# Layer pipeline: order of the query/key turns, their copies and the last hidden chunk, and the score products' waits on those copies

A Trainium2 kernel in raw Bass, reviewed for correctness before it was run.

## The reference

~~~python
import numpy as np
import jax
import jax.numpy as jnp
def _softmax(x, axis=-1):
    return jax.nn.softmax(x, axis=axis)
def _gelu(x):
    return jax.nn.gelu(x, approximate=True)
def _silu(x):
    return jax.nn.silu(x)
def _sigmoid(x):
    return jax.nn.sigmoid(x)
def _layernorm(x, axis=-1, eps=1e-05):
    m = jnp.mean(x, axis=axis, keepdims=True)
    v = jnp.var(x, axis=axis, keepdims=True)
    return (x - m) / jnp.sqrt(v + eps)
def _scatter_add(tgt, idx, src, axis=0):
    return tgt.at[idx].add(src)
def _segment_sum(src, seg, n):
    return jax.ops.segment_sum(src, seg, n)
kernel_name = 'mk_xattn_ffn_d1_seqx_r4_8a6e81'
def setup_inputs(seed: int=0):
    np.random.seed(seed)
    _w = jnp.asarray
    def _rec_inputs():
        import jax
        import jax.numpy as jnp
        _rk = jax.random.key(seed)
        x = -0.000125 + 0.9999 * jax.random.normal(jax.random.fold_in(_rk, 1), (16, 256, 256), jnp.float32)
        _lenS = 256 - jax.random.randint(jax.random.fold_in(_rk, 7), (16,), 0, max(1, 256 // 4) + 1, jnp.int32)
        _lenS2 = 77 - jax.random.randint(jax.random.fold_in(_rk, 8), (16,), 0, max(1, 77 // 4) + 1, jnp.int32)
        _ctx_768P = jax.random.normal(jax.random.fold_in(_rk, 11), (16, 16, 192), jnp.float32)
        _ctx_768c = jax.random.dirichlet(jax.random.fold_in(_rk, 511), 0.3 * jnp.ones((16,), jnp.float32), (16, 77))
        _ctx_768t = jnp.einsum('bsk,bkd->bsd', _ctx_768c, _ctx_768P)
        _ctx_768t = _ctx_768t * jax.lax.rsqrt(jnp.mean(jnp.square(_ctx_768t)) + 1e-12) * 0.953939
        ctx_768 = 0.00272024 + 0.999456 * (_ctx_768t + 0.3 * jax.random.normal(jax.random.fold_in(_rk, 611), (16, 77, 192), jnp.float32))
        return (x, ctx_768)
    x, ctx_768 = _rec_inputs()
    def _L0_xattn_setup():
        import jax, jax.numpy as jnp
        import numpy as np
        QUERY_DIM = 256
        CONTEXT_DIM = 192
        HEADS = 8
        DIM_HEAD = 64
        INNER = HEADS * DIM_HEAD
        key = jax.random.key(seed)
        ks = jax.random.split(key, 7)
        B, S, L = (8, 1024, 77)
        x = jax.random.normal(ks[0], (B, S, QUERY_DIM), dtype=jnp.float32)
        context = jax.random.normal(ks[1], (B, L, CONTEXT_DIM), dtype=jnp.float32)
        Wq = jax.random.normal(ks[2], (QUERY_DIM, INNER), dtype=jnp.float32) * QUERY_DIM ** (-0.5)
        Wk = jax.random.normal(ks[3], (CONTEXT_DIM, INNER), dtype=jnp.float32) * CONTEXT_DIM ** (-0.5)
        Wv = jax.random.normal(ks[4], (CONTEXT_DIM, INNER), dtype=jnp.float32) * CONTEXT_DIM ** (-0.5)
        Wo = jax.random.normal(ks[5], (INNER, QUERY_DIM), dtype=jnp.float32) * INNER ** (-0.5)
        bo = jax.random.normal(ks[6], (QUERY_DIM,), dtype=jnp.float32) * 0.01
        return {'x': x, 'context': context, 'Wq': Wq, 'Wk': Wk, 'Wv': Wv, 'Wo': Wo, 'bo': bo}
    _L0_xattn_all = _L0_xattn_setup()
    _L0_xattn_in = {k: v for k, v in _L0_xattn_all.items() if k in ('Wq', 'Wk', 'Wv', 'Wo', 'bo')}
    del _L0_xattn_all
    def _L0_ffn_setup():
        import jax, jax.numpy as jnp
        import numpy as np
        DIM = 256
        DEPTH = 2
        HEADS = 8
        DIM_HEAD = 64
        WINDOW = 128
        INNER = HEADS * DIM_HEAD
        HID = int(DIM * 4 * 2 / 3)
        B, N = (2, 2048)
        QK_SCALE = 8.0
        def shift_token(t):
            t1, t2 = jnp.split(t, 2, axis=-1)
            t2 = jnp.pad(t2, ((0, 0), (1, 0), (0, 0)))[:, :-1]
            return jnp.concatenate([t1, t2], axis=-1)
        def l2norm(t):
            return t / jnp.clip(jnp.linalg.norm(t, axis=-1, keepdims=True), 1e-12)
        def rotate_half(x):
            x1, x2 = jnp.split(x, 2, axis=-1)
            return jnp.concatenate([-x2, x1], axis=-1)
        def rotary_xpos(q, k):
            n = q.shape[-2]
            half_idx = jnp.arange(0, DIM_HEAD, 2, dtype=jnp.float32)
            inv_freq = 1.0 / 10000.0 ** (half_idx / DIM_HEAD)
            t = jnp.arange(n, dtype=jnp.float32)
            freqs = t[:, None] * inv_freq[None, :]
            freqs = jnp.concatenate([freqs, freqs], axis=-1)
            base = (half_idx + 0.4 * DIM_HEAD) / (1.4 * DIM_HEAD)
            power = (t - n // 2) / float(WINDOW // 2)
            scale = base[None, :] ** power[:, None]
            scale = jnp.concatenate([scale, scale], axis=-1)
            cos, sin = (jnp.cos(freqs), jnp.sin(freqs))
            q = q * cos * scale + rotate_half(q) * sin * scale
            k = k * cos / scale + rotate_half(k) * sin / scale
            return (q, k)
        def local_attention(q, k, v):
            b, h, n, d = q.shape
            w = n // WINDOW
            bq = q.reshape(b, h, w, WINDOW, d) * QK_SCALE
            bk = k.reshape(b, h, w, WINDOW, d)
            bv = v.reshape(b, h, w, WINDOW, d)
            def look_around(t):
                p = jnp.pad(t, ((0, 0), (0, 0), (1, 0), (0, 0), (0, 0)))
                return jnp.concatenate([p[:, :, :w], p[:, :, 1:]], axis=3)
            bk, bv = (look_around(bk), look_around(bv))
            bt = jnp.arange(n).reshape(w, WINDOW)
            btp = jnp.pad(bt, ((1, 0), (0, 0)), constant_values=-1)
            btk = jnp.concatenate([btp[:w], btp[1:]], axis=1)
            sim = jnp.einsum('bhwid,bhwjd->bhwij', bq, bk)
            i = bt[:, :, None]
            j = btk[:, None, :]
            mask = (i < j) | (i > j + WINDOW) | (j == -1)
            sim = jnp.where(mask, -jnp.finfo(sim.dtype).max, sim)
            attn = jax.nn.softmax(sim, axis=-1)
            out = jnp.einsum('bhwij,bhwjd->bhwid', attn, bv)
            return out.reshape(b, h, n, d)
        def _layer(x, wqkv, qs, ksc, wo, lg, lb, w1, b1, w2, b2):
            b, n, _ = x.shape
            h = shift_token(x)
            qkv = h @ wqkv
            q, k, v = jnp.split(qkv, 3, axis=-1)
            to_heads = lambda t: t.reshape(b, n, HEADS, DIM_HEAD).transpose(0, 2, 1, 3)
            q, k, v = (to_heads(q), to_heads(k), to_heads(v))
            q = l2norm(q) * qs
            k = l2norm(k) * ksc
            q, k = rotary_xpos(q, k)
            o = local_attention(q, k, v)
            o = o.transpose(0, 2, 1, 3).reshape(b, n, INNER)
            x = x + o @ wo
            h = shift_token(x)
            mu = h.mean(-1, keepdims=True)
            var = h.var(-1, keepdims=True)
            h = (h - mu) / jnp.sqrt(var + 1e-05) * lg + lb
            h = h @ w1 + b1
            a, g = jnp.split(h, 2, axis=-1)
            h = a * jax.nn.gelu(g, approximate=False)
            x = x + h @ w2 + b2
            return x
        key = jax.random.key(seed)
        ks = jax.random.split(key, 6)
        return {'x': jax.random.normal(ks[0], (B, N, DIM), jnp.float32), 'wqkv': jax.random.normal(ks[1], (DEPTH, DIM, 3 * INNER), jnp.float32) * 0.02, 'q_scale': jnp.ones((DEPTH, DIM_HEAD), jnp.float32), 'k_scale': jnp.ones((DEPTH, DIM_HEAD), jnp.float32), 'wo': jax.random.normal(ks[2], (DEPTH, INNER, DIM), jnp.float32) * 0.02, 'ln_g': jnp.ones((DEPTH, DIM), jnp.float32), 'ln_b': jnp.zeros((DEPTH, DIM), jnp.float32), 'w1': jax.random.normal(ks[3], (DEPTH, DIM, 2 * HID), jnp.float32) * 0.02, 'b1': jnp.zeros((DEPTH, 2 * HID), jnp.float32), 'w2': jax.random.normal(ks[4], (DEPTH, HID, DIM), jnp.float32) * 0.02, 'b2': jnp.zeros((DEPTH, DIM), jnp.float32)}
    _L0_ffn_all = _L0_ffn_setup()
    _L0_ffn_in = {k: v for k, v in _L0_ffn_all.items() if k in ('wqkv', 'q_scale', 'k_scale', 'wo', 'ln_g', 'ln_b', 'w1', 'b1', 'w2', 'b2')}
    del _L0_ffn_all
    return {'x': x, 'ctx_768': ctx_768, 'L0_xattn_Wq': _L0_xattn_in['Wq'], 'L0_xattn_Wk': _L0_xattn_in['Wk'], 'L0_xattn_Wv': _L0_xattn_in['Wv'], 'L0_xattn_Wo': _L0_xattn_in['Wo'], 'L0_xattn_bo': _L0_xattn_in['bo'], 'L0_ffn_wqkv': _L0_ffn_in['wqkv'], 'L0_ffn_q_scale': _L0_ffn_in['q_scale'], 'L0_ffn_k_scale': _L0_ffn_in['k_scale'], 'L0_ffn_wo': _L0_ffn_in['wo'], 'L0_ffn_ln_g': _L0_ffn_in['ln_g'], 'L0_ffn_ln_b': _L0_ffn_in['ln_b'], 'L0_ffn_w1': _L0_ffn_in['w1'], 'L0_ffn_b1': _L0_ffn_in['b1'], 'L0_ffn_w2': _L0_ffn_in['w2'], 'L0_ffn_b2': _L0_ffn_in['b2']}
def reference(x, ctx_768, L0_xattn_Wq, L0_xattn_Wk, L0_xattn_Wv, L0_xattn_Wo, L0_xattn_bo, L0_ffn_wqkv, L0_ffn_q_scale, L0_ffn_k_scale, L0_ffn_wo, L0_ffn_ln_g, L0_ffn_ln_b, L0_ffn_w1, L0_ffn_b1, L0_ffn_w2, L0_ffn_b2):
    import jax
    import jax.numpy as jnp
    def _L0_xattn_ref(x, context, Wq, Wk, Wv, Wo, bo):
        import jax, jax.numpy as jnp
        import numpy as np
        QUERY_DIM = 256
        CONTEXT_DIM = 192
        HEADS = 8
        DIM_HEAD = 64
        INNER = HEADS * DIM_HEAD
        B, S, _ = x.shape
        L = context.shape[1]
        scale = DIM_HEAD ** (-0.5)
        q = (x @ Wq).reshape(B, S, HEADS, DIM_HEAD).transpose(0, 2, 1, 3)
        k = (context @ Wk).reshape(B, L, HEADS, DIM_HEAD).transpose(0, 2, 1, 3)
        v = (context @ Wv).reshape(B, L, HEADS, DIM_HEAD).transpose(0, 2, 1, 3)
        attn = jnp.einsum('bhsd,bhld->bhsl', q, k) * scale
        attn = jax.nn.softmax(attn, axis=-1)
        out = jnp.einsum('bhsl,bhld->bhsd', attn, v)
        out = out.transpose(0, 2, 1, 3).reshape(B, S, INNER)
        return out @ Wo + bo
    def _L0_ffn_ref(x, wqkv, q_scale, k_scale, wo, ln_g, ln_b, w1, b1, w2, b2):
        import jax, jax.numpy as jnp
        import numpy as np
        DIM = 256
        DEPTH = 2
        HEADS = 8
        DIM_HEAD = 64
        WINDOW = 128
        INNER = HEADS * DIM_HEAD
        HID = int(DIM * 4 * 2 / 3)
        B, N = (2, 2048)
        QK_SCALE = 8.0
        def shift_token(t):
            t1, t2 = jnp.split(t, 2, axis=-1)
            t2 = jnp.pad(t2, ((0, 0), (1, 0), (0, 0)))[:, :-1]
            return jnp.concatenate([t1, t2], axis=-1)
        def l2norm(t):
            return t / jnp.clip(jnp.linalg.norm(t, axis=-1, keepdims=True), 1e-12)
        def rotate_half(x):
            x1, x2 = jnp.split(x, 2, axis=-1)
            return jnp.concatenate([-x2, x1], axis=-1)
        def rotary_xpos(q, k):
            n = q.shape[-2]
            half_idx = jnp.arange(0, DIM_HEAD, 2, dtype=jnp.float32)
            inv_freq = 1.0 / 10000.0 ** (half_idx / DIM_HEAD)
            t = jnp.arange(n, dtype=jnp.float32)
            freqs = t[:, None] * inv_freq[None, :]
            freqs = jnp.concatenate([freqs, freqs], axis=-1)
            base = (half_idx + 0.4 * DIM_HEAD) / (1.4 * DIM_HEAD)
            power = (t - n // 2) / float(WINDOW // 2)
            scale = base[None, :] ** power[:, None]
            scale = jnp.concatenate([scale, scale], axis=-1)
            cos, sin = (jnp.cos(freqs), jnp.sin(freqs))
            q = q * cos * scale + rotate_half(q) * sin * scale
            k = k * cos / scale + rotate_half(k) * sin / scale
            return (q, k)
        def local_attention(q, k, v):
            b, h, n, d = q.shape
            w = n // WINDOW
            bq = q.reshape(b, h, w, WINDOW, d) * QK_SCALE
            bk = k.reshape(b, h, w, WINDOW, d)
            bv = v.reshape(b, h, w, WINDOW, d)
            def look_around(t):
                p = jnp.pad(t, ((0, 0), (0, 0), (1, 0), (0, 0), (0, 0)))
                return jnp.concatenate([p[:, :, :w], p[:, :, 1:]], axis=3)
            bk, bv = (look_around(bk), look_around(bv))
            bt = jnp.arange(n).reshape(w, WINDOW)
            btp = jnp.pad(bt, ((1, 0), (0, 0)), constant_values=-1)
            btk = jnp.concatenate([btp[:w], btp[1:]], axis=1)
            sim = jnp.einsum('bhwid,bhwjd->bhwij', bq, bk)
            i = bt[:, :, None]
            j = btk[:, None, :]
            mask = (i < j) | (i > j + WINDOW) | (j == -1)
            sim = jnp.where(mask, -jnp.finfo(sim.dtype).max, sim)
            attn = jax.nn.softmax(sim, axis=-1)
            out = jnp.einsum('bhwij,bhwjd->bhwid', attn, bv)
            return out.reshape(b, h, n, d)
        def _layer(x, wqkv, qs, ksc, wo, lg, lb, w1, b1, w2, b2):
            b, n, _ = x.shape
            h = shift_token(x)
            qkv = h @ wqkv
            q, k, v = jnp.split(qkv, 3, axis=-1)
            to_heads = lambda t: t.reshape(b, n, HEADS, DIM_HEAD).transpose(0, 2, 1, 3)
            q, k, v = (to_heads(q), to_heads(k), to_heads(v))
            q = l2norm(q) * qs
            k = l2norm(k) * ksc
            q, k = rotary_xpos(q, k)
            o = local_attention(q, k, v)
            o = o.transpose(0, 2, 1, 3).reshape(b, n, INNER)
            x = x + o @ wo
            h = shift_token(x)
            mu = h.mean(-1, keepdims=True)
            var = h.var(-1, keepdims=True)
            h = (h - mu) / jnp.sqrt(var + 1e-05) * lg + lb
            h = h @ w1 + b1
            a, g = jnp.split(h, 2, axis=-1)
            h = a * jax.nn.gelu(g, approximate=False)
            x = x + h @ w2 + b2
            return x
        for l in range(DEPTH):
            x = _layer(x, wqkv[l], q_scale[l], k_scale[l], wo[l], ln_g[l], ln_b[l], w1[l], b1[l], w2[l], b2[l])
        return x
    x = x + _L0_xattn_ref(_layernorm(x, axis=-1), ctx_768, L0_xattn_Wq, L0_xattn_Wk, L0_xattn_Wv, L0_xattn_Wo, L0_xattn_bo)
    x = x + _L0_ffn_ref(_layernorm(x, axis=-1), L0_ffn_wqkv, L0_ffn_q_scale, L0_ffn_k_scale, L0_ffn_wo, L0_ffn_ln_g, L0_ffn_ln_b, L0_ffn_w1, L0_ffn_b1, L0_ffn_w2, L0_ffn_b2)
    return x
_drawn_inputs = setup_inputs
def setup_inputs(seed=0):
    import zlib
    import numpy as np
    out = dict(_drawn_inputs(seed))
    spreads = {'L0_ffn_q_scale': (1.0, 0.6),
     'L0_ffn_k_scale': (1.0, 0.6),
     'L0_ffn_ln_g': (1.0, 0.6),
     'L0_ffn_ln_b': (0.0, 0.8),
     'L0_ffn_b1': (0.0, 0.8),
     'L0_ffn_b2': (0.0, 0.1)}
    factors = {'L0_xattn_bo': 6.165}
    for name, (base, spread) in spreads.items():
        noise = np.random.default_rng([zlib.crc32(name.encode()), seed]).standard_normal(out[name].shape)
        drawn = base * np.exp(spread * noise) if base else spread * noise
        out[name] = jnp.asarray(drawn.astype(out[name].dtype))
    for name, factor in factors.items():
        out[name] = (out[name] * factor).astype(out[name].dtype)
    return out
~~~

## The kernel before

This version passed the check below.

Parts that the change does not touch are left out, as marked.

~~~python
from contextlib import ExitStack
import numpy as np
import concourse.bass as bass
from concourse import mybir
F32 = mybir.dt.float32
F32R = mybir.dt.float32r
ALU = mybir.AluOpType
ACT = mybir.ActivationFunctionType
AX = mybir.AxisListType
P = 128
SEQS, T, D = 16, 256, 256
NT = T // P
KC = D // P
HEADS, DH = 8, 64
INNER = HEADS * DH
IC = INNER // P
CTX, CD = 77, 192
LAYERS = 2
ITEMS = LAYERS * SEQS
HID = int(D * 4 * 2 / 3)
FC = -(-HID // P)
TAIL = HID - (FC - 1) * P
TAIL_G = 64
W1C = 2 * (FC - 1) + 1
QKV = 3 * INNER
EPS = 1e-5
NORM_MIN_SQ = 1e-24
QK_SCALE = 8.0
WINDOW = 128
MASKED = -1e30
FAR = 3e38
UNITS = 6
XUNITS = 4
SHIFT_PIECES = [(0, 112), (112, 15)]
GROUP = 4
GROUPS = SEQS // GROUP
GCTX = GROUP * CTX
WEIGHT = {name: n + 1 for n, name in enumerate(
# ... lines 39 to 71 left out
def build(nc, x, ctx_in, xwq, xwk, xwv, xwo, xbo, wqkv, qsc, ksc, wo, lng, lnb, w1, b1, w2, b2, rope, mask, ident, out):
    ctx = ExitStack()
    with ctx:
        def sb(name, shape, dt=F32, where=ctx):
            return where.enter_context(nc.sbuf_tensor(name, shape, dt))
        def sem(name):
            return ctx.enter_context(nc.semaphore(name))
        y_dram = nc.dram_tensor("y_state", (SEQS, P, NT, D), F32, kind="Internal").ap()
        x1_dram = nc.dram_tensor("x1_state", (SEQS, P, NT, D), F32, kind="Internal").ap()
        pb = ctx.enter_context(nc.psum_tensor("pb", [P, 8, 512], F32))
# ... lines 82 to 110 left out
        X = ExitStack()
# ... lines 112 to 141 left out
        L = ctx.enter_context(ExitStack())
# ... lines 143 to 208 left out
        pool_sum, pool_qk = sem("pool_sum"), sem("pool_qk")
        pe_qkt, act_qkt = sem("pe_qkt"), sem("act_qkt")
        pe_s, dve_max, act_exp, dve_rec, dve_pn = sem("pe_s"), sem("dve_max"), sem("act_exp"), sem("dve_rec"), sem("dve_pn")
        pe_pt, act_pt, pe_av, act_ohi, dve_olo = sem("pe_pt"), sem("act_pt"), sem("pe_av"), sem("act_ohi"), sem("dve_olo")
# ... lines 213 to 217 left out
        CONSTS = 0
# ... lines 219 to 254 left out
        LAST_CHUNKS = [0, 1, FC - 1] + list(range(2, FC - 1))
# ... lines 256 to 264 left out
        QKV_PLACE = {(0, 1): 1, (0, 0): 2, (0, 2): 3, (1, 0): 4, (1, 1): 5, (1, 2): 6}
        PHYS = [0, 1, 2, 3, 7, 4, 6, 5]
        W1_BANK = [6, 0, 1, 2, 4, 0]
        GL_PLACE = [m % 3 for m in range(FC)]
        S_BANK = [2, 7, 3, 4, 5, 6]
        PT_BANK = {0: 5, 1: 7, 4: 4, 5: 7}
        PT_BANKS = slice(4, 6)
        QT_BANKS = [slice(3, 5), slice(5, 7)]
        QKV_BANK = {(0, 0): 0, (0, 1): 1, (0, 2): 2, (1, 0): 2, (1, 1): 3, (1, 2): 4}
        WEIGHED = [1, 1, 3, 3, 2, 2]
        QKV_NEXT = (1, 0, 2)
        FIRST_BANK = {(0, 0): 4, (0, 1): 5, (0, 2): 2, (1, 0): 2, (1, 1): 3, (1, 2): 4}
# ... lines 277 to 294 left out
        def _(sp):
# ... lines 296 to 315 left out
            def load_consts():
# ... lines 317 to 333 left out
                CONSTS = 16 * len(consts)
# ... lines 335 to 436 left out
        def _(pe):
# ... lines 438 to 539 left out
            FIRST_KEYS = [2, 3, 1, 6]
# ... lines 541 to 583 left out
                if next_keys(a):
                    x_keys(*next_keys(a), 6)
                if b is not None:
                    if g == SEQS:
                        project(0, None, None, None, 0, 0)
                        pe.wait_ge(x_exp, at(b, XUNITS, XUNITS))
                        project(0, None, None, None, 0, 2)
                    x_probs(b, 2)
                    x_probs(b, 3)
                    if g == SEQS:
                        project(0, None, None, None, 1, 0)
                        project(0, None, None, None, 1, 1)
                if a is not None and a < SEQS - 1:
                    x_turn(a + 1)
                if b is not None:
                    if next_keys(a):
                        pe.wait_ge(x_ck, IC + a)
                    if a is not None:
                        pe.wait_ge(x_cv, at(a, 1, 1))
                    for t in range(NT):
                        x_values(b, was, t)
            def project(a, b, c, d, t, part):
                if t == 0 and isinstance(a, int) and a == SEQS:
                    pe.wait_ge(w_lo, WEIGHT["qkv"[part] + "1"])
                if (t, part) == (0, 1):
                    pe.wait_ge(act_xhi, at(a, 1, 1))
                    pe.wait_ge(dve_xlo, at(a, 1, 1))
                    if d is not None:
                        pe.wait_ge(dve_hg, at(d, FC, 3))
                    elif isinstance(a, int) and a == 1:
                        pe.wait_ge(x_res1, SEQS)
                elif is_first(a):
                    if (t, part) == (1, 0):
                        pe.wait_ge(act_v, 1)
                    elif (t, part) == (1, 2):
                        pe.wait_ge(dve_rope, 1)
                elif (t, part) == (0, 0):
                    if d is not None:
                        pe.wait_ge(dve_hg, at(d, FC, FC))
                elif (t, part) == (0, 2):
                    pe.wait_ge(dve_max, at(b, UNITS, 1))
                elif (t, part) == (1, 0):
                    pe.wait_ge(act_v, at(a, NT, 1))
                elif (t, part) == (1, 1):
                    if c is not None:
                        pe.wait_ge(act_h, at(c, KC, KC))
                    else:
                        pe.wait_ge(dve_max, at(b, UNITS, 3))
                else:
                    pe.wait_ge(dve_max, at(b, UNITS, 4))
                cols = slice(part * INNER, part * INNER + INNER)
                mm = split_product(bank(qkv_bank(a, t, part)), [(xt_hi[:, k * T + t * P:k * T + t * P + P],
                                                                 xt_lo[:, k * T + t * P:k * T + t * P + P],
                                                                 wqkv_hi[:, k, cols], wqkv_lo[:, k, cols]) for k in range(KC)])
                mm.then_inc(pe_qkv, 1)
            def turn_h(b, c):
                pe.wait_ge(dve_h, at(c, 1, 1))
                if b is not None:
                    pe.wait_ge(dve_max, at(b, UNITS, 3))
                for k in range(KC):
                    for t in range(NT):
                        mm = pe.transpose(pb[:, PHYS[3], k * T + t * P:k * T + t * P + P], h_n[:, t, k * P:k * P + P], id_f)
                mm.then_inc(pe_ht, 1)
            def hidden(a, b, c, m):
                if isinstance(c, int) and c == SEQS and m % 2 == 0:
                    pe.wait_ge(w11_lo, m // 2 + 1)
                if place(c, m) == 0:
                    pe.wait_ge(dve_hhi, at(c, 1, 1))
                    pe.wait_ge(dve_hlo, at(c, 1, 1))
                    if b is not None:
                        pe.wait_ge(dve_max, at(b, UNITS, UNITS))
                if m == 1 and a is not None:
                    pe.wait_ge(dve_rope, at(a, NT, 1))
                if m == 3 and a is not None:
                    pe.wait_ge(dve_rope, at(a, NT, NT))
                elif m == 3 and b is not None:
                    pe.wait_ge(dve_max, at(b, UNITS, 1))
                if gates_of(c, m, W1_BANK):
                    pe.wait_ge(dve_hg, at(c, FC, gates_of(c, m, W1_BANK)))
                for part in range(2 if m < FC - 1 else 1):
                    n = 2 * m + part
                    mm = split_product(pb[:, PHYS[W1_BANK[m]], part * T:part * T + T],
                                       [(w1_hi[:, k, n], w1_lo[:, k, n], h_hi[:, k], h_lo[:, k]) for k in range(KC)])
                mm.then_inc(pe_w1, 1)
            def scores(a, b, c, d, j):
                if j == 0:
                    pe.wait_ge(act_qkt, at(b, 4, 4))
                elif j == 1 and d is not None:
                    pe.wait_ge(dve_hg, at(d, FC, 5))
                elif j == 1 and is_first(b):
                    pe.wait_ge(act_v, NT)
                elif j == 2 and c is not None:
                    pe.wait_ge(dve_x1, at(c, 1, 1))
                win1 = j < 2
                keys = T if win1 else P
                q_cols = slice(P, T) if win1 else slice(0, P)
                heads = 512 // keys
                pe.sem_inc(scores_go, 1)
                for k in range(heads):
                    for u in (2 * j, 2 * j + 1):
                        h = heads_of(u)[k]
                        ch, r = h // 2, (h % 2) * DH
                        for rows in (slice(0, DH), slice(DH, P)):
                            mm = pe.matmul(pb[rows, PHYS[S_BANK[u]], k * keys:k * keys + keys],
                                           qk_t[r:r + DH, 0, ch, q_cols.start + rows.start:q_cols.start + rows.stop],
                                           qk_t[r:r + DH, 1, ch, 0:keys], start=True, stop=True)
                        if k == heads - 1:
                            mm.then_inc(pe_s, 1)
            def turn_p(a, b, d, u):
                pe.wait_ge(dve_pn, at(b, UNITS, u + 1))
                if u == 0:
                    pe.wait_ge(dve_max, at(b, UNITS, 5))
                elif u == 1 and d is not None:
                    pe.wait_ge(dve_x2, at(d, 1, 1))
                elif u == 4 and a is not None:
                    pe.wait_ge(act_v, at(a, NT, NT))
                elif u == 5:
                    pe.wait_ge(act_pt, at(b, UNITS, 4))
                for k in range(4):
                    mm = pe.transpose(pb[:, PHYS[PT_BANK[u]], k * P:k * P + P], p_t[:, u, k * P:k * P + P], id_f)
                mm.then_inc(pe_pt, 1)
            def turn_p_two(a, b, d, u):
                pe.wait_ge(dve_pn, at(b, UNITS, u + 2))
                if u == 0:
                    pe.wait_ge(dve_max, at(b, UNITS, 5))
                    if d is not None:
                        pe.wait_ge(dve_x2, at(d, 1, 1))
                elif u == 2:
                    pe.wait_ge(act_pt, at(b, UNITS, 2))
                else:
                    pe.wait_ge(act_pt, at(b, UNITS, 4))
                pe.sem_inc(halves_go, 1)
                for i in range(2):
                    for k in range(4):
                        mm = half_turn(PT_BANKS, (4 * i + k) * DH,
                                          lambda rows: p_t[rows, u + i, k * P:k * P + P])
                    mm.then_inc(pe_pt, 1)
            def weigh_late(a, b, c, par, half):
                if half == 0:
                    pe.wait_ge(act_pt, at(b, UNITS, 2))
                    pe.wait_ge(act_v, at(b, NT, NT))
                    if c is not None:
                        pe.wait_ge(dve_hg, at(c, FC, 1))
                for k in range(2):
                    for t in range(NT):
                        for u in (2 * half, 2 * half + 1):
                            h = heads_of(u)[k]
                            r, col = (h % 2) * DH, (h // 2 % 2) * T + P
                            mm = pe.matmul(pb[r:r + DH, PHYS[6 + half], col:col + P], v_t[:, par, t, h * DH:h * DH + DH],
                                           p_t[:, u, (2 * k + t) * P:(2 * k + t) * P + P],
                                           start=(t == 0), stop=(t == NT - 1))
                mm.then_inc(pe_av, 1)
            def weigh_early(b, par):
                pe.wait_ge(act_pt, at(b, UNITS, UNITS))
                for k in range(4):
                    for u in (4, 5):
                        h = heads_of(u)[k]
                        r, col = (h % 2) * DH, (h // 2 % 2) * T
                        mm = pe.matmul(pb[r:r + DH, PHYS[6 + h // 4], col:col + P], v_t[:, par, 0, h * DH:h * DH + DH],
                                       p_t[:, u, k * P:k * P + P], start=True, stop=True)
                mm.then_inc(pe_av, 1)
            def feed(b, c, d, k):
                if k == 0:
                    if b is not None:
                        pe.wait_ge(dve_max, at(b, UNITS, 2))
                    elif c is not None:
                        pe.wait_ge(dve_olo, at(c, 2, 2))
                if isinstance(d, int) and d == SEQS and k % 3 == 0:
                    pe.wait_ge(w21_lo, k // 3 + 1)
                pe.wait_ge(dve_hghi, at(d, FC, place(d, k) + 1))
                pe.wait_ge(pool_hglo, at(d, FC, place(d, k) + 1))
                if k == FC - 1:
                    pe.wait_ge(tail_load, at(d, 32, 32))
# ... lines 757 to 780 left out
            def turn_next(a):
                pe.wait_ge(dve_rope, at(a, NT, NT))
                turn_x(plus(a, 1))
            def turn_qk(a, b, c, half):
                if half == 0:
                    pe.wait_ge(pool_qk, at(a, NT, NT))
# ... lines 787 to 801 left out
            def run_l(g, layer=None):
# ... lines 803 to 818 left out
                    scores(a, b, c, d, 0)
                    scores(a, b, c, d, 1)
                    scores(a, b, c, d, 2)
                    feed(b, c, d, 0)
                    feed(b, c, d, 1)
                    feed(b, c, d, 2)
                    turn_h(b, c)
                    feed(b, c, d, 3)
                    feed(b, c, d, 4)
                    turn_p(a, b, d, 0)
                    feed(b, c, d, 5)
                    idle_products(4, 1)
                    turn_p(a, b, d, 1)
                    hidden(a, b, c, 0)
                    turn_p_two(a, b, d, 2)
                    hidden(a, b, c, 1)
                    turn_p(a, b, d, 4)
                    turn_p(a, b, d, 5)
                    weigh_late(a, b, c, was, 0)
                    weigh_early(b, was)
                    weigh_late(a, b, c, was, 1)
                    out_product(b, 0)
                    out_product(b, 1)
                    hidden(a, b, c, 2)
                    hidden(a, b, c, 3)
                    hidden(a, b, c, 4)
                    hidden(a, b, c, 5)
                    return
                if a is not None and not is_first(a):
                    project(a, b, c, d, 0, 1)
                if b is not None:
                    scores(a, b, c, d, 0)
                    scores(a, b, c, d, 1)
                    scores(a, b, c, d, 2)
                if a is not None and not is_first(a):
                    project(a, b, c, d, 0, 0)
                if d is not None:
                    feed(b, c, d, 0)
                    feed(b, c, d, 1)
                if c is not None:
                    turn_h(b, c)
                if a is not None and not is_first(a):
                    project(a, b, c, d, 0, 2)
                if d is not None:
                    feed(b, c, d, 2)
                    feed(b, c, d, 3)
                    feed(b, c, d, 4)
                if b is not None:
                    turn_p(a, b, d, 0)
                if a is not None and not is_first(a):
                    project(a, b, c, d, 1, 0)
                if d is not None:
                    feed(b, c, d, 5)
                if a is not None and not is_first(a):
                    project(a, b, c, d, 1, 1)
                    project(a, b, c, d, 1, 2)
                if b is not None:
                    turn_p(a, b, d, 1)
                if c is not None:
                    hidden(a, b, c, 0)
                    hidden(a, b, c, 1)
                if b is not None:
                    turn_p_two(a, b, d, 2)
                    turn_p(a, b, d, 4)
                if c is not None:
                    hidden(a, b, c, 2)
                if b is not None:
                    turn_p(a, b, d, 5)
                if b is not None:
                    weigh_late(a, b, c, was, 0)
                    weigh_early(b, was)
                    weigh_late(a, b, c, was, 1)
                if c is not None:
                    hidden(a, b, c, 3)
                if has_next(a):
                    turn_next(a)
                if is_first(a):
                    idle_products(42, 7)
                if b is not None:
                    out_product(b, 0)
                    out_product(b, 1)
                if c is not None:
                    hidden(a, b, c, 4)
                if a is not None:
                    turn_qk(a, b, c, 0)
                if c is not None:
                    hidden(a, b, c, 5)
                if a is not None:
                    turn_qk(a, b, c, 1)
            def between(g):
                pass
            x_iterations(run_x)
            l_iterations(pe, run_l, between)
        @block.scalar
        def _(act):
            def split_hi(name, src, dst):
                nc.scalar.activation(dst, src, ACT.Copy).then_inc(w_hi, 1)
            def layer_weights(g):
                if g == 2:
                    act.wait_ge(raw_b_in, 32)
                    split_hi("wo0", raw_b[:, 0:IC * D].rearrange("p (c n) -> p c n", c=IC), wo_hi[:])
                if g == 3:
                    split_hi("w20", raw_b[:, IC * D:].rearrange("p (c n) -> p c n", c=FC), w2_hi[:])
                if 4 <= g < 7:
                    act.wait_ge(raw_a_in, 32)
                    cols = slice((g - 4) * INNER, (g - 3) * INNER)
                    split_hi("qkv"[g - 4] + "0", raw_a[:].rearrange("p (c n) -> p c n", c=KC)[:, :, cols], wqkv_hi[:, :, cols])
                if 8 <= g < 11:
                    act.wait_ge(raw_a_in, 48)
                    chunks = slice((g - 8) * 4, min((g - 7) * 4, W1C))
                    split_hi("w10" + "abc"[g - 8], raw_a[:, 0:KC * W1C * P].rearrange(
                        "p (c m n) -> p c m n", c=KC, n=P)[:, :, chunks], w1_hi[:, :, chunks])
            def c_round(group):
                act.wait_ge(c_load, 16 * (group + 1))
                if group >= 2:
                    act.wait_ge(x_pv, GROUP * (group - 1))
                nc.scalar.activation(c_hi[:, group % 2], c_raw[:], ACT.Copy).then_inc(c_rounded, 1)
            def x_turned(a):
                act.wait_ge(x_tr, at(a, 1, 1))
                nc.scalar.activation(xn_hi[:].rearrange("p c t -> p (c t)"), pb[:, PHYS[4]], ACT.Copy).then_inc(x_thi, 1)
            def copy_keys(group, c, b):
                act.wait_ge(x_pk, IC * group + c + 1)
                nc.scalar.activation(xk_t[:, group % 2, c], pb[:, PHYS[b], 0:GCTX], ACT.Copy).then_inc(x_ck, 1)
            def x_exps(b, u):
                act.wait_ge(x_max, at(b, XUNITS, u + 1))
                if later(b):
                    act.wait_ge(x_ptr, at(plus(b, -1), XUNITS, u + 1))
                for k in range(4):
                    e = nc.scalar.activation(x_p[:, u, k, :], pb[:, PHYS[2 + u % 2], k * P:k * P + CTX], ACT.Exp,
                                             bias=x_nm[:, u, k:k + 1], scale=1.0, accum_out=x_sum[:, u, k:k + 1])
                e.then_inc(x_exp, 1)
            def x_probs_copy(b, u):
                act.wait_ge(x_ptr, at(b, XUNITS, u + 1))
                nc.scalar.activation(x_pt[0:CTX, u].rearrange("p k n -> p (k n)"), pb[0:CTX, PHYS[u % 2]],
                                     ACT.Copy).then_inc(x_ptc, 1)
            def x_queries_copy(a, par, half):
                act.wait_ge(x_pq, at(a, 2, half + 1))
                nc.scalar.activation(xq_t[:, par, 2 * half:2 * half + 2].rearrange("p c t -> p (c t)"), pb[:, PHYS[4 + half]],
                                     ACT.Copy, scale=DH ** -0.5).then_inc(x_cq, 1)
            def x_values_copy(a, par):
                act.wait_ge(x_pv, at(a, 1, 1))
                nc.scalar.activation(x_v[0:CTX, par], pb[0:CTX, PHYS[7]], ACT.Copy).then_inc(x_cv, 1)
            def run_x(g):
                a, b, d, par = x_roles(g)
                if g == 0:
                    act.wait_ge(xq_in, 16)
                    split_hi("xq", raw_a[:, 0:KC * INNER].rearrange("p (c n) -> p c n", c=KC), xq_hi[:])
                    x_turned(0)
                    act.wait_ge(xk_in, 16)
                    split_hi("xk", xk_raw, xk_hi[:])
                    c_round(0)
                    act.wait_ge(xv_in, 16)
                    split_hi("xv", xv_raw, xv_hi[:])
                    x_queries_copy(0, 0, 0)
                    x_queries_copy(0, 0, 1)
                    for c in range(IC):
                        copy_keys(0, c, (2, 3, 1, 6)[c])
                    x_turned(1)
                    x_values_copy(0, 0)
                    return
                if b is not None:
                    x_exps(b, 0)
                    x_exps(b, 1)
                if a is not None:
                    x_queries_copy(a, par, 0)
                if g == 1:
                    c_round(1)
                    act.wait_ge(raw_a_in, 16)
                    split_hi("xo", raw_a[:, KC * INNER:KC * INNER + IC * D].rearrange("p (c n) -> p c n", c=IC), xo_hi[:])
                layer_weights(g)
                if g in (GROUP, 2 * GROUP):
                    c_round(g // GROUP + 1)
                if g == SEQS:
                    x_hi(0)
# ... lines 993 to 1028 left out
            def square(a, t, part):
                act.wait_ge(pe_qkv, at(a, 6, QKV_PLACE[t, part]))
                if (t, part) == (1, 0):
                    act.wait_ge(dve_ss, at(a, NT, 1))
                elif (t, part) == (0, 1) and later(a):
                    act.wait_ge(dve_ss, at(plus(a, -1), NT, NT))
                nc.scalar.activation(qk_sq[:, part * INNER:part * INNER + INNER], pb[:, PHYS[qkv_bank(a, t, part)]], ACT.Square).then_inc(act_sq, 1)
# ... lines 1036 to 1044 left out
            def gelu(c, m, layer):
                ly = layer_of(c, layer)
                act.wait_ge(pe_w1, at(c, FC, place(c, m) + 1))
                if gates_of(c, m, GL_PLACE):
                    act.wait_ge(dve_hg, at(c, FC, gates_of(c, m, GL_PLACE)))
                elif later(c):
                    act.wait_ge(dve_hg, at(c, FC, place(c, m) - 2))
                w = W1_BANK[m]
# ... lines 1053 to 1065 left out
                act.wait_ge(pe_pt, at(b, UNITS, u + 1))
                nc.scalar.activation(p_t[:, u], pb[:, PHYS[PT_BANK[u]]], ACT.Copy).then_inc(act_pt, 1)
            def exps(b, j):
                heads = 2 if j < 4 else 4
                keys = 512 // heads
                act.wait_ge(dve_max, at(b, UNITS, j + 1))
                for k in range(heads):
                    pu = p_t[:, j, k * keys:k * keys + keys]
                    e = nc.scalar.activation(pu, pu, ACT.Exp, bias=s_nm[:, j, k:k + 1], scale=-1.0,
                                             accum_out=s_sum[:, j, k:k + 1])
                e.then_inc(act_exp, 1)
            def out_hi(b, k):
                act.wait_ge(pe_av, at(b, 3, 2 + k))
                nc.scalar.activation(o_hi[:, 2 * k:2 * k + 2].rearrange("p c t -> p (c t)"), pb[:, PHYS[6 + k]],
                                     ACT.Copy).then_inc(act_ohi, 1)
            def copy_qk(a, k):
                act.wait_ge(pe_qkt, at(a, 2, k // 2 + 1))
                col = k % 2 * T
                nc.scalar.activation(qk_t[:, k // 2, 2 * (k % 2):2 * (k % 2) + 2].rearrange("p c (t h n) -> p h (c t) n", t=NT, h=2),
                                     pb[:, QT_BANKS[k // 2], col:col + T].rearrange("p h (m n) -> p h m n", n=DH),
                                     ACT.Copy).then_inc(act_qkt, 1)
            def next_weights(g, m):
                if not isinstance(g, int):
                    return
                if g == SEQS - 1 and m < 3:
                    act.wait_ge(raw_a_in, 64)
                    act.wait_ge(pe_qkv, 6 * SEQS)
                    cols = slice(QKV_NEXT[m] * INNER, QKV_NEXT[m] * INNER + INNER)
                    split_hi("qkv"[QKV_NEXT[m]] + "1", raw_a[:].rearrange("p (c n) -> p c n", c=KC)[:, :, cols], wqkv_hi[:, :, cols])
                if g == SEQS + 2 and m == 0:
                    act.wait_ge(pe_w2, SEQS)
                    split_hi("w21", raw_b[:, IC * D:].rearrange("p (c n) -> p c n", c=FC), w2_hi[:])
            def run_l(g, layer=None):
                a, b, c, d, par = l_roles(g)
                if a is not None and not is_first(a):
                    square(a, 0, 1)
                if b is not None:
                    exps(b, 0)
                    exps(b, 1)
                if a is not None and not is_first(a):
                    square(a, 0, 0)
                if c is not None:
                    scale_h(c, layer)
                if b is not None:
                    exps(b, 2)
                if a is not None and not is_first(a):
                    copy_v(a, 0, par)
                if b is not None:
                    exps(b, 3)
                    exps(b, 4)
                    probs_copy(b, 0)
                if a is not None and not is_first(a):
                    square(a, 1, 0)
                    square(a, 1, 1)
                if b is not None:
                    exps(b, 5)
                    probs_copy(b, 1)
                if a is not None and not is_first(a):
                    copy_v(a, 1, par)
                if isinstance(g, int) and g == ITEMS + 1:
                    for m in gate_chunks(c):
                        gelu(c, m, layer)
                    return
                if c is not None:
                    gelu(c, 0, layer)
                if b is not None:
                    probs_copy_two(b, 2)
                    probs_copy(b, 4)
                    probs_copy(b, 5)
                    out_hi(b, 0)
                if c is not None:
                    gelu(c, 1, layer)
                if b is not None:
                    out_hi(b, 1)
                if has_next(a):
                    x_hi(plus(a, 1))
                if c is not None:
                    gelu(c, 2, layer)
                    next_weights(g, 0)
                    gelu(c, 3, layer)
                    next_weights(g, 1)
                    gelu(c, 4, layer)
                if a is not None:
                    copy_qk(a, 0)
                    copy_qk(a, 1)
                if c is not None:
                    gelu(c, 5, layer)
                    next_weights(g, 2)
                if a is not None:
                    copy_qk(a, 2)
                    copy_qk(a, 3)
            def between(g):
                if g == SEQS + 1:
                    act.wait_ge(raw_b_in, 64)
                    act.wait_ge(pe_wo, SEQS)
                    split_hi("wo1", raw_b[:, 0:IC * D].rearrange("p (c n) -> p c n", c=IC), wo_hi[:])
                elif g == SEQS + 2:
                    act.wait_ge(raw_a_in, 80)
                    act.wait_ge(pe_w1, FC * SEQS)
                    for k in range(3):
                        chunks = slice(4 * k, min(4 * k + 4, W1C))
                        split_hi("w11" + "abc"[k], raw_a[:, 0:KC * W1C * P].rearrange(
                            "p (c m n) -> p c m n", c=KC, n=P)[:, :, chunks], w1_hi[:, :, chunks])
            x_iterations(run_x)
            l_iterations(act, run_l, between)
        @block.vector
        def _(dve):
            def split_lo(name, src, hi, lo):
                dve.wait_ge(w_hi, WEIGHT[name])
                nc.vector.tensor_tensor(lo, src, hi.bitcast(F32), ALU.subtract).then_inc(w_lo, 1)
            def aggregate(mean_var, stats, s_stats, s_out, n):
                dve.wait_ge(s_stats, at(n, 1, 1))
                dve.sem_inc(stats_seen, 1)
                for t in range(NT):
                    e = nc.vector.bn_aggr(mean_var[:, t], stats[:, t])
                e.then_inc(s_out, 1)
            def x_lo(n):
                dve.wait_ge(act_xhi, at(n, 1, 1))
                nc.vector.tensor_tensor(shifted(xt_lo), pb[:, PHYS[xt_bank(n)]].rearrange("p (c t) -> p c t", c=KC),
                                        shifted(xt_hi).bitcast(F32), ALU.subtract).then_inc(dve_xlo, 1)
            def x_stats(a, par):
                dve.wait_ge(x_load[par], of_parity(a))
                for t in range(NT):
                    e = nc.vector.bn_stats(x_st[:, 0, t], x_in[:, par, t])
                e.then_inc(x_bst, 1)
            def x_normed(a, par):
                dve.wait_ge(x_rst, at(a, 1, 1))
                dve.wait_ge(x_bmv, at(a, 1, 1))
                if later(a):
                    dve.wait_ge(x_tr, at(plus(a, -1), 1, 1))
                for t in range(NT):
                    e = nc.vector.tensor_scalar(xn[:, t], x_in[:, par, t], x_mv[:, 0, t, 0:1], x_rs[:, 0, t:t + 1],
                                                ALU.subtract, ALU.mult)
                e.then_inc(x_norm, 1)
            def x_turned_lo(a):
                dve.wait_ge(x_thi, at(a, 1, 1))
                nc.vector.tensor_tensor(xn_lo[:].rearrange("p c t -> p (c t)"), pb[:, PHYS[4]],
                                        xn_hi[:].rearrange("p c t -> p (c t)").bitcast(F32),
                                        ALU.subtract).then_inc(x_tlo, 1)
            def x_maxes(b, u):
                dve.wait_ge(x_s, at(b, XUNITS, u + 1))
                nc.vector.tensor_reduce(x_nm[:, u], pb[:, PHYS[2 + u % 2]].rearrange("p (k n) -> p k n", k=4)[:, :, 0:CTX],
                                        AX.X, ALU.max, negate=True).then_inc(x_max, 1)
            def x_inverse_sums(b, u):
                dve.wait_ge(x_exp, at(b, XUNITS, u + 1))
                nc.vector.reciprocal(x_inv[:, u], x_sum[:, u]).then_inc(x_rec, 1)
            def x_norm_probs(b, u):
                dve.wait_ge(x_rec, at(b, XUNITS, u + 1))
                nc.vector.tensor_tensor(x_p[:, u], x_p[:, u], x_inv[:, u].unsqueeze(2).broadcast_to([P, 4, CTX]),
                                        ALU.mult).then_inc(x_pn, 1)
            def layer_weights(g):
                if g == 2:
                    split_lo("wo0", raw_b[:, 0:IC * D].rearrange("p (c n) -> p c n", c=IC), wo_hi[:], wo_lo[:])
                if g == 3:
                    split_lo("w20", raw_b[:, IC * D:].rearrange("p (c n) -> p c n", c=FC), w2_hi[:], w2_lo[:])
                if 4 <= g < 7:
                    cols = slice((g - 4) * INNER, (g - 3) * INNER)
                    split_lo("qkv"[g - 4] + "0", raw_a[:].rearrange("p (c n) -> p c n", c=KC)[:, :, cols],
                             wqkv_hi[:, :, cols], wqkv_lo[:, :, cols])
                if 8 <= g < 11:
                    chunks = slice((g - 8) * 4, min((g - 7) * 4, W1C))
                    split_lo("w10" + "abc"[g - 8], raw_a[:, 0:KC * W1C * P].rearrange(
                        "p (c m n) -> p c m n", c=KC, n=P)[:, :, chunks], w1_hi[:, :, chunks], w1_lo[:, :, chunks])
                if g == 12:
                    dve.wait_ge(const_in, CONSTS)
                    for layer in range(LAYERS):
                        for j, tab in enumerate((cos_t, sin_t)):
                            nc.vector.tensor_tensor(
                                tab[:, layer].rearrange("p t j d -> p t (j d)"),
                                rope_raw[:, j].rearrange("p t j d -> p t (j d)"),
                                sc_t[:, layer, j].rearrange("p j d -> p (j d)").unsqueeze(1).broadcast_to([P, NT, 2 * DH]),
                                ALU.mult).then_inc(const_made, 1)
            def c_rests(group):
                u = group % 2
                dve.wait_ge(c_rounded, group + 1)
                nc.vector.tensor_tensor(c_lo[:, u], c_raw[:, 0], c_hi[:, u, 0].bitcast(F32), ALU.subtract)
# ... lines 1242 to 1687 left out
def kernel(x, ctx_768, L0_xattn_Wq, L0_xattn_Wk, L0_xattn_Wv, L0_xattn_Wo, L0_xattn_bo, L0_ffn_wqkv, L0_ffn_q_scale,
# ... lines 1689 to 1730 left out
    for name, a in arrays.items():
        arrays[name] = a = np.ascontiguousarray(a)
        args.append(nc.dram_tensor(name, a.shape, mybir.dt.from_np(a.dtype), kind="ExternalInput").ap())
    args.append(nc.dram_tensor("out", (SEQS, T, D), F32, kind="ExternalOutput").ap())
# ... lines 1735 to 1738 left out
~~~

## The change

The change brings the transposed queries and keys of the next item into SBUF earlier. TensorE runs both `turn_qk` halves back to back before `hidden(a, b, c, 5)`, and ScalarE runs all four `copy_qk` steps before the last `gelu`. The first score group then starts once the queries and the first half of the key chunks have been copied, and the second group waits for the fourth copy. The aim is to shorten the path from the turns to the scores at each iteration boundary.

~~~diff
--- before.py
+++ after.py
@@ -665,11 +665,11 @@
                     mm = split_product(pb[:, PHYS[W1_BANK[m]], part * T:part * T + T],
                                        [(w1_hi[:, k, n], w1_lo[:, k, n], h_hi[:, k], h_lo[:, k]) for k in range(KC)])
                 mm.then_inc(pe_w1, 1)
             def scores(a, b, c, d, j):
-                if j == 0:
-                    pe.wait_ge(act_qkt, at(b, 4, 4))
-                elif j == 1 and d is not None:
+                if j < 2:
+                    pe.wait_ge(act_qkt, at(b, 4, 3 + j))
+                if j == 1 and d is not None:
                     pe.wait_ge(dve_hg, at(d, FC, 5))
                 elif j == 1 and is_first(b):
                     pe.wait_ge(act_v, NT)
                 elif j == 2 and c is not None:
@@ -900,12 +900,11 @@
                 if c is not None:
                     hidden(a, b, c, 4)
                 if a is not None:
                     turn_qk(a, b, c, 0)
+                    turn_qk(a, b, c, 1)
                 if c is not None:
                     hidden(a, b, c, 5)
-                if a is not None:
-                    turn_qk(a, b, c, 1)
             def between(g):
                 pass
             x_iterations(run_x)
             l_iterations(pe, run_l, between)
@@ -1147,14 +1146,13 @@
                     gelu(c, 4, layer)
                 if a is not None:
                     copy_qk(a, 0)
                     copy_qk(a, 1)
+                    copy_qk(a, 2)
+                    copy_qk(a, 3)
                 if c is not None:
                     gelu(c, 5, layer)
                     next_weights(g, 2)
-                if a is not None:
-                    copy_qk(a, 2)
-                    copy_qk(a, 3)
             def between(g):
                 if g == SEQS + 1:
                     act.wait_ge(raw_b_in, 64)
                     act.wait_ge(pe_wo, SEQS)
~~~

## The check

The check is the build for the chip, then a run in the instruction-level simulator with its race detector on. The run must end, and the outputs must be finite and agree with the reference within bounds. The ways it can end:

A. it passes
B. a data race: two accesses to the same memory (SBUF, PSUM or DRAM) that nothing orders, a PSUM bank conflict among them
C. a semaphore race: a wait that different increments can meet, or an increment or clear that is not ordered with a wait and can change what the wait sees
D. deadlock or hang: instructions wait on each other for ever, whether the build finds the cycle, the simulator stops, or the run times out
E. NaN or inf turns up in an output or on the way
F. wrong values: finite, but they differ from the reference by more than the check allows
G. a read of memory that was never written or still holds another tile's data, or an access out of bounds
H. the build refuses the kernel: no space, an operand or instruction that the hardware rules do not allow, or a check of the builder such as low-precision accumulation
I. the chip stops the program with an error

## The review, before the run

**SBUF data behind the weaker wait.**
- `copy_qk(a, k)` writes `qk_t[:, k // 2, 2 * (k % 2):...]`. Copies 0 and 1 bring query chunks 0-1 and 2-3, copy 2 brings key chunks 0-1, and copy 3 brings key chunks 2-3.
- `scores` with j = 0 handles units 0 and 1. `heads_of` is not shown. However, `weigh_late` puts half 0 in `PHYS[6 + half]` and `weigh_early` uses `PHYS[6 + h // 4]`, so these units hold heads 0-3, which are chunks 0-1.
- `at(b, 4, 3)` therefore covers every `qk_t` byte that j = 0 reads. Copy 3 writes disjoint chunks. j = 1 and j = 2 come after the wait for four. The SBUF side is safe.

**PSUM behind the same wait. This place deserves the least trust.**
- Copies 2 and 3 read `pb[:, QT_BANKS[1], col:col + T]`, where `QT_BANKS[1] = slice(5, 7)` indexes `pb` directly: physical banks 5 and 6. Copy 3 has `col = T`, so it reads columns 256:512 of both banks on all partitions.
- Score outputs go to `pb[rows, PHYS[S_BANK[u]], ...]`. With `S_BANK = [2, 7, 3, 4, 5, 6]` and `PHYS = [0, 1, 2, 3, 7, 4, 6, 5]`, the units land in physical banks 2, 5, 3, 7, 4, 6.
- Unit 1, in group j = 0, writes physical bank 5. At k = 0 it writes columns 0:256, and at k = 1 columns 256:512, over both row halves.
- Those last columns are exactly what copy 3 reads. The old `at(b, 4, 4)` protected this reuse, while the new `at(b, 4, 3 + j)` gives 3 at j = 0. TensorE may overwrite bank 5 while ScalarE still reads it. Even at k = 0 the two engines are in one bank and the same quadrants, which the Trainium skill's PSUM page calls a collision whatever the columns.

**Does anything else order copy 3 before those matmuls?**
- `project(a, b, c, d, 0, 1)` precedes `scores` in most iterations. It waits on `act_xhi`, which ScalarE raises in `x_hi(plus(a, 1))`, before `copy_qk` in its program order. `dve_xlo` follows from that and shows no link to `act_qkt`.
- Its `dve_hg, at(d, FC, 3)` needs only three gates, while the first gelu after copy 3 is now the sixth. For item 1 the wait is `x_res1`, from the earlier phase.
- `project(..., 0, 0)`, with `dve_hg, at(d, FC, FC)`, would order it, but it comes after all three score groups.
- `hidden(..., 5)` waits at most for the gate on the earlier user of logical bank 0 (chunk 1), which is before copy 3.
- When no next item remains, the visible branch goes straight to `scores(a, b, c, d, 0)`, leaving even less time between them.
- `pe_qkt` orders copy 3 after the turns, not before the scores. Hidden 5 and a projection may give enough time in practice, but elapsed time is not an ordering edge.

**Turn and copy reorder.**
- `turn_qk(…, 1)` now precedes hidden 5. Hidden 5 writes physical bank 0, the turns write 3-6, and hidden 4 writes physical 7, so these do not overlap.
- Previous users of banks 5 and 6 include the weighed values read by `out_hi` and the low-part pass. `out_product` comes earlier on TensorE, though its waits are in omitted lines.
- ScalarE's copies 2 and 3 need the second `pe_qkt`, which TensorE now issues before hidden 5. Gelu 5 follows on both engines, so no cycle appears.

**Counts.** Each item still gives four `act_qkt` increments, in order, from ScalarE alone. Thresholds 4b+3 and 4b+4 are each met by a single increment. Splitting the `if` chain leaves the other j = 1 and j = 2 waits as they were.

**Shapes, dtypes and numerics.** These are unchanged, and no new operand or allocation appears. If the overlap happened, a key could be copied wrong, but the missing order should be reported first.

A 9%, B 84%, C 2%, D 2%, E 0.5%, F 1.5%, G 0.5%, H 0.3%, I 0.2%

Forecast: B.

## The result

The version failed with a data race.

~~~text
PsumBankConflict: PSUM bank conflict (core 0): PE WRITE(pb) and the earlier Activation READ(pb) both use PSUM bank 5, partitions 0-31, and nothing orders them: the earlier instruction is Activation instruction #460 and engine PE is only synchronized with Activation instructions through #459. Two engines may not access one 2048-byte PSUM bank within the same 32-partition quadrant at the same time, reads included and whether or not their bytes overlap (here partitions 0-127 on Activation and 0-63 on PE): the bank is one single-ported RAM per partition and the hardware does not arbitrate. On trn2 the NEFF runs to completion and NRT reports TRAINIUM_NC_ERROR_TYPE_PSUM_COLLISION (NRT_EXEC_COMPLETED_WITH_ERR, code 1004), a colliding read can return corrupted data and a colliding Activation or DVE write is mostly dropped; measured for every pairing of a PE write, an Activation read or write and a DVE read or write in one block, clean across quadrants and across banks. Order the two with a semaphore wait, or put them on different banks. (neuron-cc's scheduler fences such pairs, in a pass concourse does not run; Tile serializes the accesses to each PSUM bank.)
Prior Instruction I-10763 : ACT Activation wait:S[pe_qkt]>=2 out=[dt.float32@qk_t_set+1536:[[2048, 128], [64, 2], [128, 4], [1, 64]]] in=[dt.float32@pb_set+2816:[[4096, 128], [512, 2], [1, 256]], 0, 1, 0] func=ActivationFunctionType.Copy  update:S[act_qkt]++1
Current Instruction I-2897 :  PE Matmult out=[dt.float32@pb_set+2560:[[4096, 64], [1, 256]]] in=[dt.float32@qk_t_set+132096:[[2048, 64], [1, 256]], dt.float32@qk_t_set+131200:[[2048, 64], [1, 64]]] start_tensor_calc=True stop_tensor_calc=True tile_size=(64, 64) tile_position=(64, 0) 
~~~

## The repair

A later version passed the same check. Against the failing version:

~~~diff
--- before.py
+++ after.py
@@ -660,21 +660,21 @@
                     pe.wait_ge(dve_max, at(b, UNITS, 1))
                 if gates_of(c, m, W1_BANK):
                     pe.wait_ge(dve_hg, at(c, FC, gates_of(c, m, W1_BANK)))
                 for part in range(2 if m < FC - 1 else 1):
                     n = 2 * m + part
                     mm = split_product(pb[:, PHYS[W1_BANK[m]], part * T:part * T + T],
                                        [(w1_hi[:, k, n], w1_lo[:, k, n], h_hi[:, k], h_lo[:, k]) for k in range(KC)])
                 mm.then_inc(pe_w1, 1)
             def scores(a, b, c, d, j):
-                if j < 2:
-                    pe.wait_ge(act_qkt, at(b, 4, 3 + j))
-                if j == 1 and d is not None:
+                if j == 0:
+                    pe.wait_ge(act_qkt, at(b, 4, 4))
+                elif j == 1 and d is not None:
                     pe.wait_ge(dve_hg, at(d, FC, 5))
                 elif j == 1 and is_first(b):
                     pe.wait_ge(act_v, NT)
                 elif j == 2 and c is not None:
                     pe.wait_ge(dve_x1, at(c, 1, 1))
                 win1 = j < 2
                 keys = T if win1 else P
                 q_cols = slice(P, T) if win1 else slice(0, P)
                 heads = 512 // keys
~~~

## Why

**The fault.** The changed wait in `scores` let the first score group start after three of the four query/key copies:

`if j < 2:`
`    pe.wait_ge(act_qkt, at(b, 4, 3 + j))`

For j = 0 this asks for three copies. Copies 0, 1 and 2 bring in the queries and key chunks 0-1, which, as far as the printed code tells, is the SBUF data the group reads. But the old wait, `pe.wait_ge(act_qkt, at(b, 4, 4))`, also kept TensorE out of a PSUM bank that copy 3 still had to read.

- Copy 3 reads `pb[:, QT_BANKS[k // 2], col:col + T]` with k = 3. `QT_BANKS[1]` is `slice(5, 7)` and col is T = 256, so it covers physical banks 5 and 6, columns 256:512, on all partitions.
- Group j = 0 writes units 0 and 1. For unit 1, `S_BANK[1]` is 7 and `PHYS[7]` is 5, so it writes bank 5.

**The message decoded.** The Activation input is `pb_set+2816` with pattern `[512, 2], [1, 256]`. Since 2816 = 5·512 + 256, it starts at bank 5, column 256, and spans two banks. Its output is `qk_t_set+1536`. One partition of `qk_t` holds 2048 elements and the keys start at 1024, so 1536 is key chunk 2. This is copy 3, the only copy with that source and target. Its wait, `S[pe_qkt]>=2`, is the second turn of the first item.

The matmul output is `pb_set+2560` = 5·512, for 64 partitions and 256 columns. That is bank 5, columns 0:256, rows 0-63: unit 1, k = 0, the first row half. Its moving operand, `qk_t_set+132096` = 64·2048 + 1024, is key chunk 0 at partition 64, so an odd head.

The columns do not overlap, but the bank and the quadrants do, and that is the conflict. The message says PE is synchronized through Activation #459 while the read is #460. That fits a wait ending at copy 2, since `copy_qk(a, 3)` directly follows `copy_qk(a, 2)`.

Nothing else supplies the order. `project(a, b, c, d, 0, 1)` stands before the scores, but its `act_xhi` increment comes from `x_hi(plus(a, 1))`, ahead of the copies in ScalarE's program order. Its `dve_xlo` increment comes from `x_lo`, which in the printed code waits for `act_xhi` alone. The last wait is `x_res1` for item 1 and a count of three gates where d is not None; neither orders copy 3.

**The repair.** The restored lines `if j == 0:` and `pe.wait_ge(act_qkt, at(b, 4, 4))` remove the fault. Once four copies are counted, all reads of banks 3-6 by the copies of that item are complete, and only then may unit 1 write bank 5. The wait adds a real completion order, so it cures the hazard and does not merely quiet the check.

Going back from `if j == 1` to `elif j == 1` has no effect of its own, because j cannot be 0 and 1 together. The repair keeps both reorderings: the two `turn_qk` halves before `hidden(a, b, c, 5)`, and the four copies before the last `gelu`. That version passed, so the reordering did not need to be undone.

In the failing version j = 1 already waited for four, and j = 2 follows it. Among the score writes, only unit 1 was therefore exposed to the copies; unit 0 writes bank 2.

**Not settled.** The check stopped at the first conflict, so how many later items would be reported is not shown. `heads_of` is left out; the message confirms an odd head in chunk 0 for unit 1, but not every head of the group, so the SBUF side of the three-copy wait was not tested separately. Keeping that wait and moving unit 1 to a bank the copies do not read might keep the earlier start, but it is not run.

## On a chip

Yes, whenever the two accesses coincide. The Trainium skill's PSUM page and the tool message say that the hardware does not arbitrate and that the run finishes with status 1004. They also say the colliding read can return wrong data, which here would put wrong key values into `qk_t`; how often the timing would coincide is not shown.

## The review in hindsight

The review chose the right letter and the right pair. The deciding step was to treat the wait on `act_qkt` as guarding two things: the copied bytes in `qk_t`, and the PSUM banks the copies read from. Having closed the first, it mapped `S_BANK` through `PHYS` and found that "Unit 1, in group j = 0, writes physical bank 5", one of the two banks in `QT_BANKS[1]`.

It also saw that disjoint columns do not help: "Even at k = 0 the two engines are in one bank and the same quadrants". The k = 0 matmul is the instruction reported. It then tested the printed waits of `project(a, b, c, d, 0, 1)` and `hidden(..., 5)` for a link to copy 3, including `x_res1` for item 1, and found none. No real flaw stands in the part that decides the result.

## What to carry to other kernels

When a wait is lowered so that a consumer may start after part of a copy-out, check two things separately: that the data it reads has arrived, and that the PSUM banks it writes are no longer being read by the remaining copies. Map logical bank tables to physical banks first, since one side may index them directly. Compare by bank and 32-partition quadrant, because different columns of one bank still conflict. Program order on one engine and likely elapsed time do not by themselves order another engine.
